# Rebalancing of the first dense phase's slot schedule: LayerNorm refinement scratch, second-pass turns, output statistics and attention parameters

A Trainium2 kernel in raw Bass, reviewed for correctness before it was run.

## The reference

~~~python
import numpy as np
import jax
import jax.numpy as jnp
def _softmax(x, axis=-1):
    return jax.nn.softmax(x, axis=axis)
def _gelu(x):
    return jax.nn.gelu(x, approximate=True)
def _silu(x):
    return jax.nn.silu(x)
def _sigmoid(x):
    return jax.nn.sigmoid(x)
def _layernorm(x, axis=-1, eps=1e-05):
    m = jnp.mean(x, axis=axis, keepdims=True)
    v = jnp.var(x, axis=axis, keepdims=True)
    return (x - m) / jnp.sqrt(v + eps)
def _scatter_add(tgt, idx, src, axis=0):
    return tgt.at[idx].add(src)
def _segment_sum(src, seg, n):
    return jax.ops.segment_sum(src, seg, n)
kernel_name = 'mk_macaron_d1_jaxref_r8_3621d6'
def setup_inputs(seed: int=0):
    np.random.seed(seed)
    _w = jnp.asarray
    def _L0_attn_setup():
        import jax, jax.numpy as jnp
        import numpy as np
        B, N, DE, H, DH = (2, 128, 128, 16, 64)
        DK = H * DH
        MIN_EXP = -30.0
        EPS = 0.0001
        key = jax.random.key(seed)
        ks = jax.random.split(key, 8)
        def g(i, shape, sc=1.0):
            return jax.random.normal(ks[i], shape, jnp.float32) * sc
        freqs = 10000.0 ** (-np.arange(DH // 2, dtype=np.float64) / (DH // 2))
        omega = jnp.asarray(np.tile(freqs[None, :], (H, 1)), jnp.float32)
        return {'x': g(0, (B, N, DE)), 'Wq': g(1, (DE, 2 * DK), 1.0 / np.sqrt(DE)), 'Wk': g(2, (DE, 2 * DK), 1.0 / np.sqrt(DE)), 'Wv': g(3, (DE, 2 * DK), 1.0 / np.sqrt(DE)), 'Wo': g(4, (2 * DK, DE), 1.0 / np.sqrt(2 * DK)), 'omega': omega, 'mu_raw': g(5, (H,)) - 2.0, 'sigma_raw': g(6, (H,)), 'eta_raw': jnp.ones((H,), jnp.float32), 'gamma_raw': jnp.ones((H,), jnp.float32), 'tau': jnp.ones((H,), jnp.float32), 'nu_raw': jnp.ones((H,), jnp.float32) * 4.0}
    _L0_attn_in = _L0_attn_setup()
    def _L0_ffn_setup():
        import jax, jax.numpy as jnp
        import numpy as np
        B, S, D = (4, 256, 128)
        E, K = (8, 2)
        H = 176
        key = jax.random.key(seed)
        kx, kr, k1, k2, k3 = jax.random.split(key, 5)
        s = 0.02
        return {'x': jax.random.normal(kx, (B, S, D), dtype=jnp.float32), 'w_router': jax.random.normal(kr, (E, D), dtype=jnp.float32) * s, 'w1': jax.random.normal(k1, (E, D, H), dtype=jnp.float32) * s, 'w2': jax.random.normal(k2, (E, H, D), dtype=jnp.float32) * s, 'w3': jax.random.normal(k3, (E, D, H), dtype=jnp.float32) * s}
    _L0_ffn_in = _L0_ffn_setup()
    _d = {'L0_attn_x': _L0_attn_in['x'], 'L0_attn_Wq': _L0_attn_in['Wq'], 'L0_attn_Wk': _L0_attn_in['Wk'], 'L0_attn_Wv': _L0_attn_in['Wv'], 'L0_attn_Wo': _L0_attn_in['Wo'], 'L0_attn_omega': _L0_attn_in['omega'], 'L0_attn_mu_raw': _L0_attn_in['mu_raw'], 'L0_attn_sigma_raw': _L0_attn_in['sigma_raw'], 'L0_attn_eta_raw': _L0_attn_in['eta_raw'], 'L0_attn_gamma_raw': _L0_attn_in['gamma_raw'], 'L0_attn_tau': _L0_attn_in['tau'], 'L0_attn_nu_raw': _L0_attn_in['nu_raw'], 'L0_ffn_w_router': _L0_ffn_in['w_router'], 'L0_ffn_w1': _L0_ffn_in['w1'], 'L0_ffn_w2': _L0_ffn_in['w2'], 'L0_ffn_w3': _L0_ffn_in['w3']}
    _x0 = _d['L0_attn_x']
    _d['L0_attn_x'] = jax.random.normal(jax.random.fold_in(jax.random.key(seed), 1), (8, 512, 128), dtype=_x0.dtype)
    del _x0
    return _d
def reference(L0_attn_x, L0_attn_Wq, L0_attn_Wk, L0_attn_Wv, L0_attn_Wo, L0_attn_omega, L0_attn_mu_raw, L0_attn_sigma_raw, L0_attn_eta_raw, L0_attn_gamma_raw, L0_attn_tau, L0_attn_nu_raw, L0_ffn_w_router, L0_ffn_w1, L0_ffn_w2, L0_ffn_w3):
    def _L0_attn_ref(x, Wq, Wk, Wv, Wo, omega, mu_raw, sigma_raw, eta_raw, gamma_raw, tau, nu_raw):
        import jax, jax.numpy as jnp
        import numpy as np
        B, N, DE, H, DH = (2, 128, 128, 16, 64)
        DK = H * DH
        MIN_EXP = -30.0
        EPS = 0.0001
        B_, N_, _ = x.shape
        H_, d_half = omega.shape
        DH_ = 2 * d_half
        DKt = H_ * DH_
        def cproj(W):
            z = x @ W
            D = W.shape[1] // 2
            zc = jax.lax.complex(z[..., :D], z[..., D:])
            return zc.reshape(B_, N_, H_, DH_)
        q, k, v = (cproj(Wq), cproj(Wk), cproj(Wv))
        om = jnp.concatenate([omega, -omega], axis=-1)
        t = jnp.arange(N_, dtype=jnp.float32)
        ang = t[:, None, None] * om[None]
        phase = jax.lax.complex(jnp.cos(ang), jnp.sin(ang))
        qr = q * phase[None]
        kr = k * phase[None]
        mu = jax.nn.sigmoid(mu_raw) + EPS
        dt = jnp.abs(t[:, None] - t[None, :])
        E = jnp.exp(jnp.clip(-mu[:, None, None] * dt[None], MIN_EXP, 0.0))
        s = jnp.einsum('bihd,bjhd->bhij', qr, jnp.conj(kr)).real
        qn = (q.real ** 2 + q.imag ** 2).sum(-1).transpose(0, 2, 1)
        kn = (k.real ** 2 + k.imag ** 2).sum(-1).transpose(0, 2, 1)
        sigma_sq = jax.nn.softplus(sigma_raw)
        eta_sq = jax.nn.softplus(eta_raw)
        gamma_sq = jax.nn.softplus(gamma_raw)
        V = (sigma_sq / (2.0 * mu))[:, None, None] * (1.0 - E * E) + (eta_sq + gamma_sq)[:, None, None]
        maha = jnp.maximum(qn[..., None] + (E * E)[None] * kn[:, :, None, :] - 2.0 * E[None] * s, 0.0) / V[None]
        nu = jax.nn.softplus(nu_raw)
        coef = (-0.5 * tau * (nu + DH_))[None, :, None, None]
        logits = coef * jnp.log1p(maha / nu[None, :, None, None]) - 0.5 * DH_ * jnp.log(V)[None]
        causal = t[:, None] >= t[None, :]
        logits = jnp.where(causal[None, None], logits, -jnp.inf)
        A = jax.nn.softmax(logits, axis=-1)
        out = jnp.einsum('bhij,bjhd->bihd', A.astype(v.dtype), v)
        y = jnp.concatenate([out.real.reshape(B_, N_, DKt), out.imag.reshape(B_, N_, DKt)], axis=-1)
        return y @ Wo
    def _L0_ffn_ref(x, w_router, w1, w2, w3):
        import jax, jax.numpy as jnp
        import numpy as np
        B, S, D = (4, 256, 128)
        E, K = (8, 2)
        H = 176
        bsz, seqlen, dim = x.shape
        xf = x.reshape(-1, dim)
        scores = jax.nn.softmax(xf @ w_router.T, axis=-1)
        expert_weights, expert_indices = jax.lax.top_k(scores, K)
        h = jax.nn.silu(jnp.einsum('td,edh->eth', xf, w1)) * jnp.einsum('td,edh->eth', xf, w3)
        y = jnp.einsum('eth,ehd->etd', h, w2)
        y_t = jnp.swapaxes(y, 0, 1)
        sel = jnp.take_along_axis(y_t, expert_indices[:, :, None], axis=1)
        out = jnp.sum(expert_weights[:, :, None] * sel, axis=1)
        return out.reshape(bsz, seqlen, dim)
    x = L0_attn_x
    x = x + 0.5 * _L0_ffn_ref(_layernorm(x, axis=-1), L0_ffn_w_router, L0_ffn_w1, L0_ffn_w2, L0_ffn_w3)
    x = x + _L0_attn_ref(_layernorm(x, axis=-1), L0_attn_Wq, L0_attn_Wk, L0_attn_Wv, L0_attn_Wo, L0_attn_omega, L0_attn_mu_raw, L0_attn_sigma_raw, L0_attn_eta_raw, L0_attn_gamma_raw, L0_attn_tau, L0_attn_nu_raw)
    x = x + 0.5 * _L0_ffn_ref(_layernorm(x, axis=-1), L0_ffn_w_router, L0_ffn_w1, L0_ffn_w2, L0_ffn_w3)
    return x
_drawn_inputs = setup_inputs
def setup_inputs(seed=0):
    import zlib
    import numpy as np
    out = dict(_drawn_inputs(seed))
    spreads = {'L0_attn_eta_raw': (1.0, 0.6),
     'L0_attn_gamma_raw': (1.0, 0.6),
     'L0_attn_tau': (1.0, 0.2),
     'L0_attn_nu_raw': (4.0, 0.6)}
    factors = {'L0_ffn_w_router': 8.0, 'L0_ffn_w1': 8.0, 'L0_ffn_w2': 8.0, 'L0_ffn_w3': 8.0}
    for name, (base, spread) in spreads.items():
        noise = np.random.default_rng([zlib.crc32(name.encode()), seed]).standard_normal(out[name].shape)
        drawn = base * np.exp(spread * noise) if base else spread * noise
        out[name] = jnp.asarray(drawn.astype(out[name].dtype))
    for name, factor in factors.items():
        out[name] = (out[name] * factor).astype(out[name].dtype)
    return out
~~~

## The kernel before

This version passed the check below.

Parts that the change does not touch are left out, as marked.

~~~python
from contextlib import ExitStack
import numpy as np
import concourse.bass as bass
from concourse import mybir
F32 = mybir.dt.float32
F32R = mybir.dt.float32r
ALU = mybir.AluOpType
ACT = mybir.ActivationFunctionType
AX = mybir.AxisListType
P = 128
D = 128
B, N = 8, 512
TILES = N // P
TT = B * TILES
H, DH = 16, 64
NE, FH = 8, 176
HC = NE * FH // P
LN_EPS = 1e-5
MU_EPS = 1e-4
MIN_EXP = -30.0
MASKED = -1e18
COEF_MIN = 1e-20
HIGHEST = 3.0e38
OFF = {0: 0, 2: 128, 3: 512, 1: 1024}
ORDER = (0, 2, 3, 1)
SW = 1280
(NEG_MU, NEG_A, A_PLUS_B, LAM_SCALE, NEG_LN_NU, INV_COEF, COEF, NEG_NU_A, NEG_COEF, U_MIN) = range(10)
NPAR = 10
TWO_PI_HI, TWO_PI_MID = 6.28125, 0.0019350051879882812
TWO_PI_LO = float(2 * np.pi - TWO_PI_HI - TWO_PI_MID)
ROUND_MAGIC = 12582912.0
PI_BELOW = 3.1415925
# ... lines 33 to 59 left out
def dense_phase(nc, s, layer):
    first, last_phase = layer == 0, layer == 1
    tag = f"_d{layer}"
    with ExitStack() as ctx:
        sb = lambda name, shape, dt=F32: ctx.enter_context(nc.sbuf_tensor(name + tag, shape, dt))
        sem = lambda name: s.D1[name] if last_phase and name in s.D1 else ctx.enter_context(nc.semaphore(name + tag))
        silu = s.silu1 if last_phase else sb("silu", [P, 2, N])
        gated = sb("gated", [P, 2, N])
        hid = sb("hid", [P, 2, N])
# ... lines 69 to 71 left out
        GT = 3 * TILES
        if last_phase:
            wexp, xn, w, sm = s.wexp1, s.xn1, s.w1_, s.sm1
            var, root_y, rstd, shift = s.var1, s.root1, s.rstd1, s.shift1
            gap, e_s, second = s.gap1, s.e_s1, s.second1
        else:
            wexp = sb("wexp", [P, 2, TILES, NE, P // NE])
            xn = sb("xn", [P, 2, TILES, P])
            var, root_y, rstd, shift = (sb(n, [P, TT]) for n in ("var", "root_y", "rstd", "shift"))
            sm = sb("sm", [P, 4, GT])
            gap, e_s, second = (sb(n, [P, GT, NE]) for n in ("gap", "e_s", "second"))
# ... lines 83 to 85 left out
        y_slot, y_out, y_turned, x_done, stored = (sem(n) for n in (
            "y_slot", "y_out", "y_turned", "x_done", "stored"))
        var_done, ln_done, root_done, rstd_done, dve = (sem(n) for n in (
            "var_done", "ln_done", "root_done", "rstd_done", "dve"))
        xn_dve, xn_act, xt_done, xhi_done, xlo_done = (sem(n) for n in (
            "xn_dve", "xn_act", "xt_done", "xhi_done", "xlo_done"))
        logit_done, gap_done, exp_done, w_done, wexp_first, wexp_act, wb_done = (sem(n) for n in (
            "logit_done", "gap_done", "exp_done", "w_done", "wexp_first", "wexp_act", "wb_done"))
        if first:
            raw = s.early[:, 0:3 * HC * P]
            w13_raw = raw[:, 0:2 * HC * P].rearrange("p (a c) -> p a c", a=2)
            w2_raw = raw[:, 2 * HC * P:3 * HC * P]
            wv_raw = raw[:, 0:H * P].rearrange("p (h k) -> p h k", h=H)
            wo_raw = raw[:, H * P:2 * H * P].rearrange("p (h k) -> p h k", h=H)
            wr_raw = sb("wr_raw", [P, NE])
            head_in = sb("head_in", [P, 6, H])
            sc = sb("sc", [P, 16, 4 * H])
            stats = sb("stats", [P, TT, 6])
            wvT = sb("wvT", [P, N])
            omega = sb("omega", [P, 4])
            t_row = sb("t_row", [P, N])
            half_pi = sb("half_pi", [P, 1])
            angle, cos_t, sin_t, nsin_t = (
                s.early[:, 3 * HC * P + k * 4 * N:3 * HC * P + (k + 1) * 4 * N].rearrange("p (g t) -> p g t", g=4)
                for k in range(4))
            head_sem, wr_in, ident_in, w13_in, w2_in, angle_in, cst_in, wvo_in = (sem(n) for n in (
                "head_sem", "wr_in", "ident_in", "w13_in", "w2_in", "angle_in", "cst_in", "wvo_in"))
            sm_e, sm_ln, wr_hi, wr_lo, w13_hi, w13_lo, w2_hi, w2_lo = (sem(n) for n in (
                "sm_e", "sm_ln", "wr_hi", "wr_lo", "w13_hi", "w13_lo", "w2_hi", "w2_lo"))
            wv_t, wv_sb, wp_mm, wp_hi, wp_lo = (sem(n) for n in ("wv_t", "wv_sb", "wp_mm", "wp_hi", "wp_lo"))
            ang_done, turns_done, wrap_done, abs_done, cos_done, sin_done, trig_out = (sem(n) for n in (
                "ang_done", "turns_done", "wrap_done", "abs_done", "cos_done", "sin_done", "trig_out"))
            stats_raw = sem("stats_raw")
            x_in = [sem(f"x_in{q}") for q in range(4)]
        g_bank = (s.pS[:, 0:N], s.pQK[:, 0:N])
        u_bank = (s.pS[:, N:2 * N], s.pQK[:, N:2 * N])
        if last_phase:
            g_bank, u_bank = g_bank[::-1], u_bank[::-1]
        y_bank = (s.p6[:], s.p7[:])
        w_bank = (s.p5[:], s.pS[:, 2 * N:3 * N])
        SLOTS = B * HC
        COPY, TURN, ADD, STATS, AGGR = range(1, 6)
        GROUPS = ((0, 2), (2, 5), (5, 8))
        TURN_AT = {2: 6, 3: 8, 4: 10, 5: 38, 6: 40, 7: 42}
        LOGIT_AT = {2: 12, 3: 12, 4: 13, 5: 45, 6: 45, 7: 46}
        ROUTE_AT = (None, 13, 46)
        EXP_AT = (None, 14, 47)
        EXPAND_AT = {b: (b - 1) * HC + 8 for b in range(2, B)}
        SPREAD_AT = {b: (b - 1) * HC + 9 for b in range(1, B)}
        REFINED = {1: 2, 2: 3, 5: 4, 7: 5}
        AGAIN_AT = {0: 51, 1: 53, 2: 62, 3: 76, 4: 82, 5: 84} if first else {}
        VALUE_AT = (24, 34, 56, 67) if first else ()
        PIECES = ((0, 2), (2, 5), (5, HC))
        PIECES2 = ((0, 3), (3, HC))
        def turn_bank(j, e):
            return y_bank[(e // HC + 1) % 2]
        def value_bank(g):
            return w_bank[(VALUE_AT[g] // HC + 1) % 2]
        def scratch(g):
            bank = w_bank[(1, 0, 1)[g]]
            n = (GROUPS[g][1] - GROUPS[g][0]) * TILES
            part = lambda lo: bank[:, lo * GT * NE:lo * GT * NE + n * NE].rearrange("p (t e) -> p t e", e=NE)
            return bank[:, 0:n * 2 * NE].rearrange("p (t a e) -> p t a e", a=2, e=NE), part(2), part(3), part(4)
        def at(table, e):
            for b, slot in table.items():
                if slot == e:
                    return b
            return None
        def group_of(b):
            return sum(b >= lo for lo, hi in GROUPS) - 1
        def tiles(b0, b1):
            return slice(b0 * TILES, b1 * TILES)
        def turned_before(e):
            return 2 + sum(slot < e for slot in (*TURN_AT.values(), *AGAIN_AT.values()))
        block = ctx.enter_context(nc.Block())
        @block.sync
        def _(sp):
            if first:
                x_d = s.x.rearrange("b (i p) d -> p (b i) d", p=P)
                def load_x(q):
                    sp.dma_start(s.x_sb[:, q * 8:(q + 1) * 8, :], x_d[:, q * 8:(q + 1) * 8, :]).then_inc(x_in[q], 16)
                sp.dma_start(head_in[:], s.head_vec.partition_broadcast(P)).then_inc(head_sem, 16)
                load_x(0)
                sp.dma_start(s.ident[:], s.ident_d).then_inc(ident_in, 16)
                sp.dma_start(wr_raw[:], s.w_router).then_inc(wr_in, 16)
                sp.dma_start(s.prio[:], s.prio_d.partition_broadcast(P)).then_inc(wr_in, 16)
                sp.dma_start(w13_raw[:, 0], s.w1).then_inc(w13_in, 16)
                sp.dma_start(w13_raw[:, 1], s.w3).then_inc(w13_in, 16)
                load_x(1)
                sp.dma_start(w2_raw.rearrange("p (c n) -> p c n", c=HC),
# ... lines 176 to 193 left out
                sp.wait_ge(trig_out, 48)
                sp.wait_ge(wp_lo, 4)
                sp.dma_start(s.wqk_raw, s.wqk[0]).then_inc(s.S["w_in"], 16)
                for q, table in enumerate((1, 2, 2, 1)):
# ... lines 198 to 202 left out
                sp.dma_start(s.crossed[DH:P, :], s.by_sin[0:DH, :]).then_inc(s.S["crossed_in"], 16)
            else:
                for c in range(B - 1):
                    sp.wait_ge(x_done, c + 1)
# ... lines 207 to 214 left out
        def _(pe):
            def turn_x(j, bank):
                pe.wait_ge(xn_act, j + 1 if first else j - 1)
                if j < 2:
                    pe.wait_ge(xn_dve, j + 1)
                else:
                    pe.wait_ge(xlo_done, j)
                for q in range(TILES):
                    last = pe.transpose(bank[:, q * P:(q + 1) * P], xn[:, j % 2, q], s.ident[:])
                last.then_inc(xt_done, 1)
            def route(b):
# ... lines 226 to 237 left out
            def spread(b):
# ... lines 239 to 243 left out
                if b in REFINED and (first or b < 3):
                    pe.wait_ge(rstd_done, REFINED[b])
                for q in range(TILES):
                    last = pe.transpose(w_bank[b % 2][:, q * P:(q + 1) * P],
# ... lines 248 to 358 left out
        def _(a):
# ... lines 360 to 364 left out
            def copy_out(c):
                a.wait_ge(y_slot, (c + 1) * HC)
                wait(a, y_turned, c)
                a.activation(yT[:], y_bank[c % 2], ACT.Copy, scale=0.5).then_inc(y_out, 1)
            def root(n, b0, b1):
                nc.scalar.preload_act_table_set("natural_log_exp_and_others")
                a.wait_ge(var_done, n + 1)
                a.activation(root_y[:, tiles(b0, b1)], var[:, tiles(b0, b1)], ACT.Ln).then_inc(ln_done, 1)
                a.wait_ge(ln_done, n + 1)
                a.activation(root_y[:, tiles(b0, b1)], root_y[:, tiles(b0, b1)], ACT.Exp,
                             scale=-0.5).then_inc(root_done, 1)
            def normalise(j, q0, q1):
                b = j % B
# ... lines 378 to 383 left out
                if q1 == TILES:
                    last.then_inc(xn_act, 1)
            def high(j, bank):
                b = j % B
                a.wait_ge(xt_done, j + 1)
                a.activation(s.xT[0][:, b * N:(b + 1) * N], bank, ACT.Copy).then_inc(xhi_done, 1)
            def exponentials(g):
                n = (GROUPS[g][1] - GROUPS[g][0]) * TILES
# ... lines 392 to 417 left out
            if first:
# ... lines 419 to 428 left out
                root(0, 0, 2)
                a.wait_ge(rstd_done, 1)
                normalise(0, TILES // 2, TILES)
                normalise(1, TILES // 2, TILES)
# ... lines 433 to 446 left out
            for e in range(SLOTS):
# ... lines 448 to 456 left out
                if b is not None:
                    high(b, turn_bank(b, e))
                b = at(AGAIN_AT, e)
                if b is not None:
                    high(B + b, turn_bank(b, e))
                b = at(EXPAND_AT, e)
                if b is not None:
                    expand(b)
                if first and e == 2:
                    root(1, 2, 5)
                if e in EXP_AT:
                    if first or e == EXP_AT[1]:
                        root(EXP_AT.index(e) + 1, *((5, B), (0, 3))[EXP_AT.index(e) - 1])
                    exponentials(EXP_AT.index(e))
                if first and e == 72:
                    root(4, 3, 6)
                for j0, table in ((0, TURN_AT), (B, AGAIN_AT)):
                    b = at(table, e + 2)
                    if b is not None:
                        a.wait_ge(rstd_done, (2 if b < 5 else 3) if j0 == 0 else 4 + b // 3)
                        normalise(j0 + b, 0, TILES // 2)
                    b = at(table, e + 1)
                    if b is not None:
                        normalise(j0 + b, TILES // 2, TILES)
                if first and e == 83:
                    a.wait_ge(s.S["w_in"], 16)
                    a.activation(s.wqk0[0], s.wqk_raw, ACT.Copy).then_inc(s.S["w_hi"], 1)
                for g in range(4 if first else 0):
                    if e == (0, 1, 3, 12)[g]:
                        angles(g)
# ... lines 487 to 498 left out
                if e - 2 in VALUE_AT:
                    g = VALUE_AT.index(e - 2)
                    a.wait_ge(wp_mm, g + 1)
                    a.activation(s.wp[0][:, g * N:(g + 1) * N], value_bank(g), ACT.Copy).then_inc(wp_hi, 1)
            if first:
                nc.scalar.preload_act_table_set("natural_log_exp_and_others")
                a.wait_ge(s.S["arg_done"], 1)
                a.activation(s.decay0, s.decay0, ACT.Exp).then_inc(s.S["decay_done"], 1)
                a.wait_ge(s.S["cos_done"], 1)
                a.activation(s.squares, s.pQK[:], ACT.Square).then_inc(s.S["sq_done"], 1)
            if first:
                copy_out(B - 1)
            for half in range(0 if first else 2):
                cols = slice(half * N // 2, (half + 1) * N // 2)
                a.wait_ge(y_slot, SLOTS)
# ... lines 514 to 516 left out
        def _(g):
# ... lines 518 to 521 left out
                g.tensor_tensor(halves[1], w13_raw[:, :, cols], halves[0].bitcast(F32),
                                ALU.subtract).then_inc(w13_lo, 1)
            def down_low(n):
                cols = slice(PIECES2[n][0] * P, PIECES2[n][1] * P)
                g.wait_ge(w2_hi, n + 1)
                g.tensor_tensor(s.w2s[1][:, cols], w2_raw[:, cols], s.w2s[0][:, cols].bitcast(F32),
                                ALU.subtract).then_inc(w2_lo, 1)
            if first:
                weights_low(0)
                weights_low(1)
                weights_low(2)
                down_low(0)
                down_low(1)
            for e in range(SLOTS):
                par = e % 2
                g.wait_ge(hi_done, e + 1)
                wait(g, y_slot, e - 1)
                g.tensor_tensor(hid_lo[:, par], hid[:, par], hid_hi[:, par].bitcast(F32),
                                ALU.subtract).then_inc(lo_done, 1)
        @block.vector
        def _(v):
            count = [0]
            def step(ins):
                count[0] += 1
                ins.then_inc(dve, 1)
                v.wait_ge(dve, count[0])
            ts, tt, stt = v.tensor_scalar, v.tensor_tensor, v.scalar_tensor_tensor
            def moments(b):
                v.wait_ge(x_in[b // 2], 16)
                for t in range(b * TILES, (b + 1) * TILES):
                    last = v.bn_stats(stats[:, t, :], s.x_sb[:, t, :])
                last.then_inc(stats_raw, 1)
            def aggregate(b0, b1):
                v.wait_ge(stats_raw, b1)
                for t in range(b0 * TILES, b1 * TILES):
                    last = v.bn_aggr(s.mv[:, t, :], stats[:, t, :])
                step(last)
            def variance(b0, b1):
                ts(var[:, tiles(b0, b1)], s.mv[:, tiles(b0, b1), 1], LN_EPS, None, ALU.add).then_inc(var_done, 1)
            def refine(n, b0, b1, bank):
                at_ = tiles(b0, b1)
                size_ = (b1 - b0) * TILES
                t, mean = bank[:, N - 2 * size_:N - size_], bank[:, N - size_:N]
                v.wait_ge(root_done, n + 1)
                step(v.tensor_copy(t, root_y[:, at_]))
                step(tt(t, t, root_y[:, at_], ALU.mult))
                step(tt(t, t, var[:, at_], ALU.mult))
                step(ts(t, t, -0.5, 1.5, ALU.mult, ALU.add))
                step(tt(rstd[:, at_], t, root_y[:, at_], ALU.mult))
                step(ts(mean, s.mv[:, at_, 0], -1.0, None, ALU.mult))
                tt(shift[:, at_], mean, rstd[:, at_], ALU.mult).then_inc(rstd_done, 1)
            def normalise(j, q0, q1):
                b = j % B
                for q in range(q0, q1):
                    t = b * TILES + q
                    last = ts(xn[:, j % 2, q], s.x_sb[:, t, :], s.mv[:, t, 0:1], rstd[:, t:t + 1],
                              ALU.subtract, ALU.mult)
                last.then_inc(xn_dve, 1)
            def low(j, bank):
                b = j % B
                cols = slice(b * N, (b + 1) * N)
                v.wait_ge(xhi_done, j + 1)
                tt(s.xT[1][:, cols], bank, s.xT[0][:, cols].bitcast(F32), ALU.subtract).then_inc(xlo_done, 1)
            wide = lambda x, n: x.unsqueeze(2).broadcast_to([P, n, NE])
            flat = lambda x: x.rearrange("p t e -> p (t e)")
            def size(g):
                return (GROUPS[g][1] - GROUPS[g][0]) * TILES
            def route_gap(g):
                n = size(g)
                both, logits, _, _ = scratch(g)
                v.wait_ge(logit_done, GROUPS[g][1])
                step(v.tensor_copy(second[:, 0:n], both[:, :, 1]))
                step(tt(logits, both[:, :, 0], second[:, 0:n], ALU.add))
                step(v.tensor_reduce(sm[:, 0, 0:n], logits, AX.X, ALU.max))
                tt(gap[:, 0:n], logits, wide(sm[:, 0, 0:n], n), ALU.subtract).then_inc(gap_done, 1)
            def prio(n):
                return s.prio[:].unsqueeze(1).broadcast_to([P, n, NE])
            def prefer(pick, k, n, out):
                step(tt(pick, pick, prio(n), ALU.mult))
                step(v.tensor_reduce(sm[:, k, 0:n], pick, AX.X, ALU.max))
                step(tt(out, pick, wide(sm[:, k, 0:n], n), ALU.is_equal))
            def route_first(g):
                n = size(g)
                _, logits, pick, _ = scratch(g)
                step(tt(pick, logits, wide(sm[:, 0, 0:n], n), ALU.is_equal))
            def route_rest(g):
                n = size(g)
                _, _, pick, rest = scratch(g)
                v.wait_ge(gap_done, g + 1)
                step(stt(rest, pick, -HIGHEST, gap[:, 0:n], ALU.mult, ALU.add))
# ... lines 612 to 632 left out
            def weigh(e):
# ... lines 634 to 637 left out
                wait(v, lo_done, e - 1)
                tt(hid[:, par], w_bank[c % 2], gated[:, par], ALU.mult).then_inc(hid_done, 1)
            def add_out(c):
                v.wait_ge(y_turned, c + 1)
# ... lines 642 to 648 left out
            def aggregate_out(c):
                aggregate_from = B + c + 1
                v.wait_ge(stats_raw, aggregate_from)
                for t in range(c * TILES, (c + 1) * TILES):
                    last = v.bn_aggr(s.mv[:, t, :], stats[:, t, :])
                step(last)
            def wrap(g, part):
                wait(v, wrap_done, 6 * g + part)
                if part == 0:
                    v.wait_ge(ang_done, g + 1)
                    op = ts(cos_t[:, g], angle[:, g], float(1 / (2 * np.pi)), ROUND_MAGIC, ALU.mult, ALU.add)
                elif part == 1:
                    op = ts(cos_t[:, g], cos_t[:, g], ROUND_MAGIC, None, ALU.subtract)
                elif part < 5:
                    size_ = (TWO_PI_HI, TWO_PI_MID, TWO_PI_LO)[part - 2]
                    op = stt(angle[:, g], cos_t[:, g], -size_, angle[:, g], ALU.mult, ALU.add)
                else:
                    op = ts(angle[:, g], angle[:, g], PI_BELOW, -PI_BELOW, ALU.min, ALU.max)
                op.then_inc(wrap_done, 1)
            q = lambda k, j: sc[:, k, j * H:(j + 1) * H]
            par_ = lambda k: s.params[:, :, k]
            def softplus():
                raw = head_in[:, 1:5].rearrange("p a h -> p (a h)")
                step(ts(sc[:, 5], raw, -1.0, None, ALU.mult))
                step(tt(sc[:, 1], sc[:, 5], raw, ALU.max))
                v.memset(sc[:, 12], 0.0).then_inc(sm_e, 1)
                v.wait_ge(sm_ln, 2)
                step(ts(sc[:, 3], sc[:, 2], 1.0, None, ALU.add))
                v.memset(sc[:, 13], 0.0).then_inc(sm_e, 1)
                step(ts(sc[:, 5], sc[:, 3], -1.0, None, ALU.add))
# ... lines 679 to 688 left out
            def params_mu():
# ... lines 690 to 693 left out
                step(v.reciprocal(q(9, 3), q(9, 2)))
            def params_a():
                sigma = q(8, 0)
                step(tt(q(9, 3), q(9, 3), sigma, ALU.mult))
# ... lines 698 to 700 left out
                step(tt(par_(A_PLUS_B), q(11, 0), q(9, 3), ALU.add))
            def params_nu():
                nu = q(8, 3)
                step(tt(par_(NEG_NU_A), par_(NEG_A), nu, ALU.mult))
                step(tt(par_(U_MIN), q(11, 0), nu, ALU.mult))
                step(ts(q(11, 1), nu, float(DH), -0.5, ALU.add, ALU.mult))
                step(tt(q(11, 1), q(11, 1), head_in[:, 5], ALU.mult))
                step(ts(q(11, 2), q(11, 1), -1.0, None, ALU.mult))
            def params_coef():
                step(tt(q(11, 2), q(11, 2), q(11, 1), ALU.max))
                step(ts(q(11, 2), q(11, 2), COEF_MIN, -COEF_MIN, ALU.is_lt, ALU.mult))
                step(ts(q(11, 3), q(11, 2), 1.0 / COEF_MIN, 1.0, ALU.mult, ALU.add))
                step(tt(q(11, 1), q(11, 1), q(11, 3), ALU.mult))
                step(tt(par_(COEF), q(11, 1), q(11, 2), ALU.add))
            def params_lam():
                step(ts(par_(NEG_COEF), par_(COEF), -1.0, None, ALU.mult))
                step(v.reciprocal(par_(INV_COEF), par_(COEF)))
                step(ts(par_(LAM_SCALE), par_(INV_COEF), -0.5 * DH, -1.0, ALU.mult, ALU.add))
                v.wait_ge(sm_ln, 4)
                step(ts(par_(NEG_LN_NU), sc[:, 10, 0:H], -1.0, None, ALU.mult))
            if first:
                v.memset(s.ones[:], 1.0)
                v.memset(half_pi[:], float(np.pi / 2))
# ... lines 724 to 730 left out
                tt(s.wr[:, NE:2 * NE], wr_raw[:], s.wr[:, 0:NE].bitcast(F32), ALU.subtract).then_inc(wr_lo, 1)
                refine(0, 0, 2, w_bank[0])
                v.wait_ge(rstd_done, 1)
                normalise(0, 0, TILES // 2)
                normalise(1, 0, TILES // 2)
# ... lines 736 to 745 left out
            gate(0)
            if first:
                moments(2)
                moments(3)
            for e in range(SLOTS):
# ... lines 751 to 757 left out
                if b is not None:
                    low(b, turn_bank(b, e - 1))
                b = at(AGAIN_AT, e - 1)
                if b is not None:
                    low(B + b, turn_bank(b, e - 1))
                for g in (1, 2):
                    if e == ROUTE_AT[g]:
                        route_gap(g)
                    if e == ROUTE_AT[g] + 1:
                        route_first(g)
                    if e == ROUTE_AT[g] + 2:
                        prefer(scratch(g)[2], 1, size(g), scratch(g)[2])
                    if e == ROUTE_AT[g] + 3:
                        route_rest(g)
                        route_second(g)
                    if e == ROUTE_AT[g] + 4:
                        prefer(scratch(g)[3], 2, size(g), second[:, 0:size(g)])
                        route_both(g)
                    if e == ROUTE_AT[g] + 5:
                        route_weights(g)
                if not first:
                    if e == 1:
                        refine(1, 2, 5, w_bank[1])
                    if e == 10:
                        variance(5, B)
                    if e == 19:
                        refine(2, 5, B, w_bank[0])
                    continue
                if e == 0:
                    aggregate(2, 4)
                    moments(4)
                if e == 1:
                    aggregate(4, 5)
                    variance(2, 5)
                if e == 3:
                    refine(1, 2, 5, w_bank[1])
                if e == 4:
                    moments(5)
                if e == 5:
                    moments(6)
                if e == 8:
                    moments(7)
                if e == 10:
                    aggregate(5, B)
                    variance(5, B)
                if e == 19:
                    refine(2, 5, B, w_bank[0])
                if c > 1 and k == STATS:
                    moments_out(c - 1)
                if c > 1 and k == AGGR:
                    aggregate_out(c - 1)
                if e == 20:
                    moments_out(0)
                if e == 21:
                    aggregate_out(0)
                if e == 39:
                    variance(0, 3)
                if e == 48:
                    refine(3, 0, 3, w_bank[1])
                if e == 71:
                    variance(3, 6)
                if e == 73:
                    v.wait_ge(wp_lo, 4)
                    refine(4, 3, 6, w_bank[1])
                for g in range(4):
                    if e == (28, 40, 61, 72)[g]:
                        cols = slice(g * N, (g + 1) * N)
                        v.wait_ge(wp_hi, g + 1)
                        tt(s.wp[1][:, cols], value_bank(g), s.wp[0][:, cols].bitcast(F32), ALU.subtract).then_inc(wp_lo, 1)
                    for part in range(6):
                        if e == ((2, 6, 12, 19, 22, 23), (24, 29, 30, 31, 32, 33), (34, 35, 42, 44, 45, 53),
                                 (55, 56, 57, 63, 64, 65))[g][part]:
                            wrap(g, part)
                if e == 66:
                    params_mu()
                if e == 67:
                    params_a()
                if e == 68:
                    params_nu()
                if e == 74:
                    params_coef()
                if e == 75:
                    params_lam()
                if e == 77:
                    v.tensor_copy(s.hp0, s.params[:, 0, :]).then_inc(s.S["hp_done"], 1)
                if e == 78:
                    v.wait_ge(s.S["hp_done"], 1)
                    ts(s.decay0, s.dist[:], s.hp0[:, NEG_MU:NEG_MU + 1], MIN_EXP, ALU.mult,
                       ALU.max).then_inc(s.S["arg_done"], 1)
                if e == 85:
                    v.wait_ge(s.S["w_hi"], 1)
                    tt(s.wqk0[1], s.wqk_raw, s.wqk0[0].bitcast(F32), ALU.subtract).then_inc(s.S["w_lo"], 1)
            if first:
                two = lambda t: t.rearrange("p (a t) -> p a t", a=2)
                both = lambda t: t.unsqueeze(1).broadcast_to([P, 2, N])
                v.wait_ge(s.S["trig_in0"], 128)
                v.wait_ge(s.S["qk_done"], 1)
                tt(two(s.by_sin), two(s.pQK[:]), both(s.sin0), ALU.mult).then_inc(s.S["bs_done"], 1)
                tt(two(s.by_cos), two(s.pQK[:]), both(s.cos0), ALU.mult).then_inc(s.S["cos_done"], 1)
            if first:
                add_out(B - 1)
            for half in range(0 if first else 2):
                v.wait_ge(y_turned, B + half)
                xc = s.x_sb[:, TT - TILES + 2 * half:TT - TILES + 2 * half + 2, :]
                tt(xc, w_bank[half][:, half * N // 2:(half + 1) * N // 2].rearrange("p (a b) -> p a b", a=2), xc,
                   ALU.add).then_inc(x_done, 1)
def attention_phase(nc, s):
    PAIRS = H * B
    with ExitStack() as ctx:
        sb = lambda name, shape, dt=F32: ctx.enter_context(nc.sbuf_tensor(name, shape, dt))
        sem = lambda name: ctx.enter_context(nc.semaphore(name))
        decay = (s.decay0, sb("decay1", [P, SW]))
        lam = (s.lam0, sb("lam1", [P, N]))
        cos = (s.cos0, sb("cos1", [P, N]))
        sin = (s.sin0, sb("sin1", [P, N]))
        hp = (s.hp0, sb("hp1", [P, NPAR]))
        wqk = (s.wqk0, [sb(f"wqk1_{half}", [P, 2 * P], F32R) for half in ("hi", "lo")])
        decay2, wqk_raw, by_cos, by_sin, crossed = s.decay2, s.wqk_raw, s.by_cos, s.by_sin, s.crossed
        squares, rot, knorm, u, z = s.squares, s.rot, s.knorm, s.u, s.z
        qnorm = sb("qnorm", [P, 2, TILES])
        ek = sb("ek", [P, SW])
# ... lines 879 to 885 left out
        S = s.S
# ... lines 887 to 892 left out
        HALVES = ((slice(0, N), ORDER[:2]), (slice(N, SW), ORDER[2:]))
        LATE = slice(6 * TILES, 8 * TILES)
        late_xn = (val_odd[6], val_odd[7])
        scratch = s.p7[:, N - 4 * TILES:N - 2 * TILES], s.p7[:, N - 2 * TILES:N]
        FIRST, STEPS, TAIL = -1, 2 * B, 5
# ... lines 898 to 904 left out
        def values_made(i, r):
            return i * B + (r // 16) * B + (r % B + 1 if parity(r) == 0 else B)
        FRONT, EXP, LN, LAM, MASK = 1, 2, 3, 4, 5
        D = s.D1
# ... lines 909 to 946 left out
        def _(pe):
# ... lines 948 to 955 left out
            def norms(i, r):
# ... lines 957 to 960 left out
                if n == PAIRS - 1:
                    pe.wait_ge(D["rstd_done"], 1)
                if live(i, r - 2) and parity(r - 2) == 0:
                    wait(pe, S["val_done"], values_made(i, r - 2))
# ... lines 965 to 1014 left out
            def head_route(b):
# ... lines 1016 to 1023 left out
                last.then_inc(D["logit_done"], 1)
            def head_products(bank):
                pe.wait_ge(D["xlo_done"], 2)
                xT = (s.xT[0][:, 0:N], s.xT[1][:, 0:N])
                for j, cols in enumerate((slice(0, P), slice(HC * P, (HC + 1) * P))):
                    last = mm3(pe, bank[:, j * N:(j + 1) * N], tuple(h[:, cols] for h in s.w13), xT, True, True)
                last.then_inc(D["guw_done"], 1)
            def head_products_next(bank):
                pe.wait_ge(S["trc_done"], PAIRS)
                xT = (s.xT[0][:, 0:N], s.xT[1][:, 0:N])
# ... lines 1034 to 1086 left out
        def _(a):
# ... lines 1088 to 1160 left out
            def late_high(j):
                a.wait_ge(S["late_xt"], j + 1)
                a.activation(s.xT[0][:, (6 + j) * N:(7 + j) * N], s.p7[:], ACT.Copy).then_inc(S["late_hi"], 1)
            def head_root(n, b0, b1):
                at_ = slice(b0 * TILES, b1 * TILES)
                a.wait_ge(D["var_done"], n + 1)
                a.activation(s.root1[:, at_], s.var1[:, at_], ACT.Ln).then_inc(D["ln_done"], 1)
                a.wait_ge(D["ln_done"], n + 1)
                a.activation(s.root1[:, at_], s.root1[:, at_], ACT.Exp, scale=-0.5).then_inc(D["root_done"], 1)
            def head_high(j):
                a.wait_ge(D["xt_done"], j + 1)
# ... lines 1172 to 1246 left out
        def _(v):
# ... lines 1248 to 1324 left out
            def late_moments():
# ... lines 1326 to 1332 left out
                v.wait_ge(S["late_mv"], 1)
                v.tensor_scalar(s.late_var, s.mv[:, LATE, 1], LN_EPS, None, ALU.add).then_inc(S["late_var"], 1)
            def late_refine():
                t, mean = scratch
# ... lines 1337 to 1345 left out
                v.tensor_tensor(s.late_rstd, t, s.late_root, ALU.mult).then_inc(S["late_step"], 1)
                v.tensor_scalar(mean, s.mv[:, LATE, 0], -1.0, None, ALU.mult).then_inc(S["late_step"], 1)
                v.wait_ge(S["late_step"], 6)
                v.tensor_tensor(s.late_shift, mean, s.late_rstd, ALU.mult).then_inc(S["late_rstd"], 1)
            def late_low(j):
                cols = slice((6 + j) * N, (7 + j) * N)
                v.wait_ge(S["late_hi"], j + 1)
                v.tensor_tensor(s.xT[1][:, cols], s.p7[:], s.xT[0][:, cols].bitcast(F32),
                                ALU.subtract).then_inc(S["late_lo"], 1)
            def head_variance(b0, b1):
                at_ = slice(b0 * TILES, b1 * TILES)
                v.wait_ge(S["mv_done"], b1)
                v.tensor_scalar(s.var1[:, at_], s.mv[:, at_, 1], LN_EPS, None, ALU.add).then_inc(D["var_done"], 1)
            steps_done = [0]
            def step(ins):
# ... lines 1361 to 1363 left out
            def head_refine():
                t, mean = s.p5[:, N - 4 * TILES:N - 2 * TILES], s.p5[:, N - 2 * TILES:N]
                v.wait_ge(D["root_done"], 1)
                step(v.tensor_copy(t, s.root1[:, pair]))
                step(v.tensor_tensor(t, t, s.root1[:, pair], ALU.mult))
# ... lines 1369 to 1371 left out
                step(v.tensor_scalar(mean, s.mv[:, pair, 0], -1.0, None, ALU.mult))
                v.tensor_tensor(s.shift1[:, pair], mean, s.rstd1[:, pair], ALU.mult).then_inc(D["rstd_done"], 1)
            def head_normalise():
                v.wait_ge(D["rstd_done"], 1)
                for j in range(2):
                    for q in range(TILES):
# ... lines 1378 to 1468 left out
def program(nc, args, out):
    with ExitStack() as ctx:
        sb = lambda name, shape, dt=F32: ctx.enter_context(nc.sbuf_tensor(name, shape, dt))
        ps = lambda name, shape: ctx.enter_context(nc.psum_tensor(name, shape, F32))
        s = Shared(args, out)
        s.trig_d = nc.dram_tensor("trig_d", [3, H, DH // 2, N], F32, kind="Internal").ap()
# ... lines 1475 to 1509 left out
        s.S = {n: ctx.enter_context(nc.semaphore(n)) for n in names.split()}
        names = ("guw_done silu_done var_done ln_done root_done rstd_done xn_dve xt_done xhi_done xlo_done "
                 "logit_done gap_done exp_done w_done wexp_first wb_done head_step")
        s.D1 = {n: ctx.enter_context(nc.semaphore(n + "_d1")) for n in names.split()}
# ... lines 1514 to 1527 left out
def kernel(**inputs):
# ... lines 1529 to 1559 left out
    args = {n: nc.dram_tensor(f"in_{n}", v.shape, F32, kind="ExternalInput").ap() for n, v in arrays.items()}
    out = nc.dram_tensor("out_x", (B, N, D), F32, kind="ExternalOutput").ap()
# ... lines 1562 to 1565 left out
~~~

## The change

The change evens out Vector engine work across the 88 slots of the first dense phase. `refine` can now be issued in two parts, and the refinement, moments, wrap and parameter steps move to less loaded slots. The last refinement takes its scratch from `w_bank[0]` once chunk 6's routing weights are used up, so the PE's `spread(7)` no longer waits for it. The second-pass turns in `AGAIN_AT` move later to match.

~~~diff
--- before.py
+++ after.py
@@ -131,10 +131,10 @@
         ROUTE_AT = (None, 13, 46)
         EXP_AT = (None, 14, 47)
         EXPAND_AT = {b: (b - 1) * HC + 8 for b in range(2, B)}
         SPREAD_AT = {b: (b - 1) * HC + 9 for b in range(1, B)}
-        REFINED = {1: 2, 2: 3, 5: 4, 7: 5}
-        AGAIN_AT = {0: 51, 1: 53, 2: 62, 3: 76, 4: 82, 5: 84} if first else {}
+        REFINED = {1: 2, 2: 3, 5: 4}
+        AGAIN_AT = {0: 53, 1: 60, 2: 62, 3: 81, 4: 83, 5: 85} if first else {}
         VALUE_AT = (24, 34, 56, 67) if first else ()
         PIECES = ((0, 2), (2, 5), (5, HC))
         PIECES2 = ((0, 3), (3, HC))
         def turn_bank(j, e):
@@ -557,20 +557,22 @@
                     last = v.bn_aggr(s.mv[:, t, :], stats[:, t, :])
                 step(last)
             def variance(b0, b1):
                 ts(var[:, tiles(b0, b1)], s.mv[:, tiles(b0, b1), 1], LN_EPS, None, ALU.add).then_inc(var_done, 1)
-            def refine(n, b0, b1, bank):
+            def refine(n, b0, b1, bank, parts=(0, 1)):
                 at_ = tiles(b0, b1)
                 size_ = (b1 - b0) * TILES
                 t, mean = bank[:, N - 2 * size_:N - size_], bank[:, N - size_:N]
-                v.wait_ge(root_done, n + 1)
-                step(v.tensor_copy(t, root_y[:, at_]))
-                step(tt(t, t, root_y[:, at_], ALU.mult))
-                step(tt(t, t, var[:, at_], ALU.mult))
-                step(ts(t, t, -0.5, 1.5, ALU.mult, ALU.add))
-                step(tt(rstd[:, at_], t, root_y[:, at_], ALU.mult))
-                step(ts(mean, s.mv[:, at_, 0], -1.0, None, ALU.mult))
-                tt(shift[:, at_], mean, rstd[:, at_], ALU.mult).then_inc(rstd_done, 1)
+                if 0 in parts:
+                    v.wait_ge(root_done, n + 1)
+                    step(v.tensor_copy(t, root_y[:, at_]))
+                    step(tt(t, t, root_y[:, at_], ALU.mult))
+                    step(tt(t, t, var[:, at_], ALU.mult))
+                if 1 in parts:
+                    step(ts(t, t, -0.5, 1.5, ALU.mult, ALU.add))
+                    step(tt(rstd[:, at_], t, root_y[:, at_], ALU.mult))
+                    step(ts(mean, s.mv[:, at_, 0], -1.0, None, ALU.mult))
+                    tt(shift[:, at_], mean, rstd[:, at_], ALU.mult).then_inc(rstd_done, 1)
             def normalise(j, q0, q1):
                 b = j % B
                 for q in range(q0, q1):
                     t = b * TILES + q
@@ -799,45 +801,44 @@
                     moments(7)
                 if e == 10:
                     aggregate(5, B)
                     variance(5, B)
-                if e == 19:
-                    refine(2, 5, B, w_bank[0])
-                if c > 1 and k == STATS:
+                if e in (16, 19):
+                    refine(2, 5, B, w_bank[0], (e // 19,))
+                if e == 52 if c == 4 else c > 1 and k == STATS:
                     moments_out(c - 1)
-                if c > 1 and k == AGGR:
+                if e == 54 if c == 4 else c > 1 and k == AGGR:
                     aggregate_out(c - 1)
                 if e == 20:
                     moments_out(0)
                 if e == 21:
                     aggregate_out(0)
                 if e == 39:
                     variance(0, 3)
-                if e == 48:
-                    refine(3, 0, 3, w_bank[1])
+                if e in (50, 51):
+                    refine(3, 0, 3, w_bank[1], (e - 50,))
                 if e == 71:
                     variance(3, 6)
-                if e == 73:
-                    v.wait_ge(wp_lo, 4)
-                    refine(4, 3, 6, w_bank[1])
+                if e == 76:
+                    refine(4, 3, 6, w_bank[0])
                 for g in range(4):
                     if e == (28, 40, 61, 72)[g]:
                         cols = slice(g * N, (g + 1) * N)
                         v.wait_ge(wp_hi, g + 1)
                         tt(s.wp[1][:, cols], value_bank(g), s.wp[0][:, cols].bitcast(F32), ALU.subtract).then_inc(wp_lo, 1)
                     for part in range(6):
-                        if e == ((2, 6, 12, 19, 22, 23), (24, 29, 30, 31, 32, 33), (34, 35, 42, 44, 45, 53),
+                        if e == ((2, 6, 12, 21, 22, 23), (24, 29, 30, 31, 32, 33), (34, 35, 42, 44, 45, 53),
                                  (55, 56, 57, 63, 64, 65))[g][part]:
                             wrap(g, part)
-                if e == 66:
+                if e == 62:
                     params_mu()
+                if e == 65:
+                    params_a()
                 if e == 67:
-                    params_a()
+                    params_nu()
                 if e == 68:
-                    params_nu()
+                    params_coef()
                 if e == 74:
-                    params_coef()
-                if e == 75:
                     params_lam()
                 if e == 77:
                     v.tensor_copy(s.hp0, s.params[:, 0, :]).then_inc(s.S["hp_done"], 1)
                 if e == 78:
~~~

## The check

The check is the build for the chip, then a run in the instruction-level simulator with its race detector on. The run must end, and the outputs must be finite and agree with the reference within bounds. The ways it can end:

A. it passes
B. a data race: two accesses to the same memory (SBUF, PSUM or DRAM) that nothing orders, a PSUM bank conflict among them
C. a semaphore race: a wait that different increments can meet, or an increment or clear that is not ordered with a wait and can change what the wait sees
D. deadlock or hang: instructions wait on each other for ever, whether the build finds the cycle, the simulator stops, or the run times out
E. NaN or inf turns up in an output or on the way
F. wrong values: finite, but they differ from the reference by more than the check allows
G. a read of memory that was never written or still holds another tile's data, or an access out of bounds
H. the build refuses the kernel: no space, an operand or instruction that the hardware rules do not allow, or a check of the builder such as low-precision accumulation
I. the chip stops the program with an error

## The review, before the run

Geometry: HC = 11, SLOTS = 88, and chunk c covers slots 11c to 11c+10. `weigh(e)` must sit in the lines left out at the top of the Vector loop, because the non-first path leaves the slot at `continue`. It therefore runs before the refinements of its slot.

**Least trusted: `refine(4, 3, 6, w_bank[0])` at e = 76.**
- Slot 76 is the last of chunk 6, and `weigh(76)` reads `w_bank[6 % 2]`, which is all 512 columns of `w_bank[0]`.
- `refine` then writes `t` at columns 488:500 and `mean` at 500:512 of the same bank.
- The only wait shown between them is `v.wait_ge(root_done, n + 1)`. ACT's `root(4, 3, 6)` at slot 72 meets it, before `weigh(76)` exists.
- `weigh(76)` signals `hid_done`, but nothing shown makes Vector wait for 77 of it. The wait inside `weigh`, `wait(v, lo_done, e - 1)`, reaches only slot 74.
- The old code met the same hazard at slots 72 and 73: the value subtraction read `w_bank[1]`, then `refine` wrote it. It guarded that with `v.wait_ge(wp_lo, 4)`. That guard is gone and no counterpart guards the new bank.
- The Trainium skill's VectorE page says the pipeline drain between two Vector ops is no data fence. What it measured is read-after-write, and this is write-after-read. Issue order should keep the values right, so the danger is a race report and not wrong numbers.

**Second doubt: the turn at 81.**
- `AGAIN_AT[3] = 81` is k = 4 of chunk 7 and uses `y_bank[0]`, which `add_out(6)` reads on Vector at slot 80.
- Earlier turns that reuse an output bank had k of at least 5.
- `turn_x` waits for `xn_act` and `xlo_done >= 11`. Neither covers that add, because `low(10)` ran at slot 63.
- An `x_done` wait may stand in the omitted PE loop. Without one, order through the previous slot's down product could be one slot short.

**Third doubt: ACT against Vector at slot 51.**
- ACT's `normalise(8, …)` at slot 51 waits for `rstd_done >= 4`, which Vector now raises in its own slot 51. Before, the signal came one slot earlier.
- This closes into a cycle only if ACT issues the silu that Vector's slot 51 needs after the normalise. The omitted lines at the head of ACT's slot most likely issue it first.

**Checked and found sound**
- `refine(2)` split at 16 and 19: `16 // 19 = 0` and `19 // 19 = 1`. `t` at 488:500 survives, because routing scratch ends at column 480 and `spread(2)` waits for `rstd_done >= 3`.
- `refine(3)` split at 50 and 51: `e - 50` gives 0 and 1. It shares `w_bank[1]` with routing in disjoint columns, and `spread(5)` at 53 waits for 4.
- Step counts: `step` waits for each running count, so splitting a refinement leaves the `dve` arithmetic intact.
- Root and variance: `root_done` 3, 4 and 5 come from ACT slots 14, 47 and 72. Vector asks at 16, 50 and 76.
- `REFINED[7]` removed: `spread(7)` writes `w_bank[1]`, which `refine(4)` no longer uses. The value read at 72 precedes the spread at 75 by three slots, as 28/31 and 61/64 do without a `REFINED` entry.
- Statistics: `moments_out(3)` at 52 and `aggregate_out(3)` at 54 keep `stats_raw` in order. `variance(3, 6)` at 71 still follows the aggregates at 54, 60 and 71.
- The conditional parses as `(e == 52) if c == 4 else (c > 1 and k == STATS)`.
- `xn`: turns 81, 83 and 85 are two apart. ACT's `high` waits for the earlier turn before that half of `xn` is overwritten. The last `low` lands at slot 86, inside the loop.
- `turned_before(55)` is 9, which matches nine `low` calls through slot 54.
- Parameters: mu, a, nu, coef, lam keep their order at 62, 65, 67, 68 and 74, before the `hp0` copy at 77. `wrap(0, 3)` at 21 still precedes part 4 at 22.
- The formulas are unchanged, so there is no numerical shift and no new uninitialised read.

Chances: A 38%, B 49%, C 1%, D 7%, E 1%, F 2%, G 1%, H 1%, I 0%.

Forecast: B

## The result

The version failed with a data race.

~~~text
RaceCondition: Single-core race (core 0)
WRITE(pV) without proper synchronization with prior op READ(pV) which is DVE instruction #447, but this WRITE is only synchronized with DVE instructions through #446.
Prior Instruction I-3481 : DVE TensorTensor wait:S[lo_done_d0]>=75 out=[dt.float32@hid_d0_set:[[1024, 128], [1, 512]]] in=[dt.float32@pV_set:[[1024, 128], [1, 512]], dt.float32@gated_d0_set:[[1024, 128], [1, 512]]] op=AluOpType.mult  update:S[hid_done_d0]++1
Current Instruction I-3485 : DVE TensorCopy wait:S[root_done_d0]>=5 out=[dt.float32@pV_set+488:[[1024, 128], [1, 12]]] in=[dt.float32@root_y_d0_set+12:[[32, 128], [1, 12]]]  update:S[dve_d0]++1
~~~

## The repair

A later version passed the same check. Against the failing version:

~~~diff
--- before.py
+++ after.py
@@ -813,18 +813,19 @@
                 if e == 21:
                     aggregate_out(0)
                 if e == 39:
                     variance(0, 3)
                 if e in (50, 51):
                     refine(3, 0, 3, w_bank[1], (e - 50,))
                 if e == 71:
                     variance(3, 6)
                 if e == 76:
+                    v.wait_ge(hid_done, e + 1)
                     refine(4, 3, 6, w_bank[0])
                 for g in range(4):
                     if e == (28, 40, 61, 72)[g]:
                         cols = slice(g * N, (g + 1) * N)
                         v.wait_ge(wp_hi, g + 1)
                         tt(s.wp[1][:, cols], value_bank(g), s.wp[0][:, cols].bitcast(F32), ALU.subtract).then_inc(wp_lo, 1)
                     for part in range(6):
                         if e == ((2, 6, 12, 21, 22, 23), (24, 29, 30, 31, 32, 33), (34, 35, 42, 44, 45, 53),
                                  (55, 56, 57, 63, 64, 65))[g][part]:
~~~

## Why

**The fault.** Vector writes scratch into a PSUM bank that its own preceding multiply may still be reading, and no semaphore wait between the two covers that multiply.

The new call is `refine(4, 3, 6, w_bank[0])` at `e == 76`. With HC = 11, slot 76 is `6 * 11 + 10`, the last slot of chunk 6. In that slot `weigh` issues `tt(hid[:, par], w_bank[c % 2], gated[:, par], ALU.mult).then_inc(hid_done, 1)`, with c = 6 and par = 0. It reads 512 columns of `w_bank[0]`.

`refine` covers three batches, so `size_` is 12. Its scratch `t` starts at column 512 - 24 = 488, and `mean` at 500. Its first write is `step(v.tensor_copy(t, root_y[:, at_]))`.

The tool's text matches each number:
- The prior read waits for `lo_done_d0` at 75, which is `e - 1` for e = 76. It reads the first 512 columns of `pV`, whose rows are 1024 elements long, and writes `hid_d0` at offset 0, which is par 0.
- The current write waits for `root_done_d0` at 5, which is `n + 1` for n = 4. It writes 12 columns at `pV_set+488` and reads `root_y` from 12, which is 3 * 4.

So the first 512 columns of `pV` are the bank called `w_bank[0]`. The multiply is DVE instruction #447, and the write is ordered only behind #446. Neither wait helps. `root_done` 5 comes from ACT's `root(4, 3, 6)` at its slot 72, and 75 of `lo_done` reports slots 0 to 74.

The in-loop refinements at 3, 16 and 19, and 50 and 51 use the bank of the opposite parity to the running chunk. The old one at 73 did too. There the hazard was the value subtraction at slot 72 reading `w_bank[1]`, and `v.wait_ge(wp_lo, 4)` covered it. The change moved to the running chunk's own bank and dropped that wait, with nothing in its place.

**The repair.** The one added line is `v.wait_ge(hid_done, e + 1)`. Each `weigh` raises `hid_done` by one, so 77 means the multiplies of slots 0 to 76 have completed, the reader included. One wait before the call is enough, because every later write in `refine` follows the first copy.

This is a real ordering and cures the race. It cannot block on itself, since the multiply it waits for is already issued ahead of it on the same engine.

The rest of the change stands unaltered in the passing version: the later turns, the split refinements, the moved statistics and parameters, and the removed `REFINED[7]`. None of it caused this failure. Restoring `wp_lo` 4 would not report the completion of `weigh(76)` (not run).

**Not settled.** The text does not say which wait ordered the write behind #446. The failing run stopped at this report, so only the repaired run clears the second doubt, the turn at 81, and only under this check.

## On a chip

Harm on a chip is not shown, and probably the values would hold: both instructions are on VectorE, whose queue the Trainium skill (VectorE: DVE Perf Modes; TensorE: Matmul & The Clock Gate) describes as strictly in order with a flush after each operation, though the VectorE page adds that a next operation that is not held starts earlier. The same VectorE page warns that the flush is no data fence, but its measurements are of a read after a write, and this is a write after a read, so nothing shown settles the case. A PSUM bank collision is not the danger, since the pages report that between two different engines or between two TensorE writes, and both accesses here are VectorE's.

## The review in hindsight

The forecast was right, and for the reason the tool gave. The deciding step was to place `refine(4, 3, 6, w_bank[0])` in slot 76 of chunk 6, see that `weigh(76)` reads `w_bank[6 % 2]`, and then test each available wait. It worked out that `wait(v, lo_done, e - 1)` "reaches only slot 74" and that `root_done` is raised before `weigh(76)` exists. The tool's text shows these two waits at 75 and 5. Noticing that the deleted `v.wait_ge(wp_lo, 4)` had guarded the same kind of hazard on the old bank strengthened the case.

The second and third doubts, the turn at 81 and the ACT order at slot 51, did not stop the repaired version, which keeps both. The review held them below the first, which was the right order. It also predicted a race report and not wrong numbers. The report confirms the first half, and no run shows what the values would have been.

## What to carry to other kernels

When scratch moves to another buffer, list the last reader of the new buffer, even on the same engine, and find a wait that counts that reader's completion. A wait deleted along with the old buffer may have guarded its last reader, so ask what plays that part for the new one. Count what an existing wait really reaches: a wait for `e - 1` completions leaves the instruction just issued uncovered.
